# A change to a kernel

A Trainium2 kernel in raw Bass. Each change is traced through the code before it is run; then its result is given, and at the end why.

## The inputs

From the reference program:

~~~python
kernel_name = 'mk_adaln_ffn_d1_seqx_r8_5de5d0'
~~~

The reference program's inputs, by name, type and shape:

~~~text
x: float32 [32, 32, 256]
cond_2048: float32 [32, 256]
L0_cond_ada_w: float32 [256, 1536]
L0_cond_ada_b: float32 [1536]
L0_cond_qkv_w: float32 [256, 6144]
L0_cond_qkv_b: float32 [6144]
L0_cond_out_w: float32 [2048, 256]
L0_cond_out_b: float32 [256]
L0_cond_ffn_w1: float32 [256, 1024]
L0_cond_ffn_b1: float32 [1024]
L0_cond_ffn_w2: float32 [1024, 256]
L0_cond_ffn_b2: float32 [256]
L0_ffn_w1: float32 [1024, 256]
L0_ffn_g1: float32 [256]
L0_ffn_w2: float32 [1024, 256]
L0_ffn_g2: float32 [256]
L0_ffn_w3: float32 [256, 1024]
L0_ffn_g3: float32 [1024]
~~~

## The kernel

This version passes the check below. Parts that the changes do not touch are left out, as marked.

~~~python
from contextlib import ExitStack
import concourse.bass as bass
from concourse import mybir
F32 = mybir.dt.float32
F32R = mybir.dt.float32r
BF16 = mybir.dt.bfloat16
F16 = mybir.dt.float16
FP8 = mybir.dt.float8e4
ALU = mybir.AluOpType
ACT = mybir.ActivationFunctionType
AX = mybir.AxisListType
P = 128
# ... lines 13 to 42 left out
def adaln_bitffn(nc, x, cond, ada_w, ada_b, qkv_w, qkv_b, out_w, out_b, ffn_w1, ffn_b1, ffn_w2, ffn_b2,
# ... lines 44 to 54 left out
    MLP = ffn_w1.shape[1]
    MT = MLP // P
# ... lines 57 to 59 left out
    NQ = T // QT
# ... lines 61 to 86 left out
    with ExitStack() as ctx:
# ... lines 88 to 190 left out
        late_h = [at(f"late_h{t}", [P, MLP], F32, floor.where["w_hi0"] + 4 * MLP * t)[:, :] for t in range(2)]
# ... lines 192 to 195 left out
        late_xg = at("late_xg", [P, 2, 2, D], F32, floor.where["wo_lo0"])
        late_hqt = [at(f"late_hqt{i}", [P, MT, P], BF16, floor.where["wo_hi0"] + 2 * MLP * i) for i in range(2)]
        ada_w_sb = work[:, 0:KD * 6 * D].rearrange("p (k c) -> p k c", k=KD)
        tern_stage = [work[:, 0:2 * MLP], work[:, 2 * MLP:4 * MLP], stage[:, 0:2 * MLP]]
        f1_stage = stage[:, SLOT:SLOT + 2 * MLP].rearrange("p (k c) -> p k c", k=KD)
        f2_stage = work[:, 0:2 * MLP].rearrange("p (m c) -> p m c", m=MT)
        wo_stage = stage[:, WO:].rearrange("p (h d) -> p h d", h=HG)
        gate_rows = gate1[0:NB, :, :].rearrange("p a b -> p (a b)")
        gate_bias = xa[0:NB, :, :].rearrange("p a b -> p (a b)")
        cond_rows = scores[0:NB, :, :].rearrange("p a b -> p (a b)")
        bias_rows = v_sb[0:NBIAS, 0, 0:P]
        proj_banks, att_banks, wide_banks = [ctx.enter_context(nc.psum_tensor(name, [P, 2, 512], F32))
                                             for name in ("proj_banks", "att_banks", "wide_banks")]
        proj_bank, att_bank, wide_bank = [[pair[:, i, :] for i in range(2)] for pair in (proj_banks, att_banks, wide_banks)]
        out_bank, turn_bank = [ctx.enter_context(nc.psum_tensor(name, [P, 512], F32)) for name in ("out_bank", "turn_bank")]
        packed = proj_bank[0][:, 0:2 * HG * TB]
        def att_pairs(u):
            return att_banks, (proj_banks if u == NU - 1 else wide_banks)
        def att_from(u, p):
            return att_pairs(u)[p][:, :, 0:2 * HG * TB].rearrange("p j (a c) -> p j a c", c=TB)
        def att_to(split, p):
# ... lines 217 to 223 stand in the diff
        ident_made = sem("ident_made")
        const_made = sem("const_made")
        ident_h_made = sem("ident_h_made")
        cond_in = sem("cond_in")
        bias_in = sem("bias_in")
        ada2_in = sem("ada2_in")
        gate_bias_in = sem("gate_bias_in")
        rows_in = sem("rows_in")
        g3_in = sem("g3_in")
        g_scaled = sem("g_scaled")
        wo_in = sem("wo_in")
        vw_in = sem("vw_in")
        f1_in = sem("f1_in")
        f2_in = sem("f2_in")
        gates_out = sem("gates_out")
        gate1_in = sem("gate1_in")
        gate2_in = sem("gate2_in")
        turned0 = sem("turned0")
        cols_made = sem("cols_made")
        ada_mm = sem("ada_mm")
        ada_made = sem("ada_made")
# ... lines 245 to 303 left out
        x2_lo_made = sem("x2_lo_made")
# ... lines 305 to 307 left out
        h_lo_made = sem("h_lo_made")
        h_lo_dve = sem("h_lo_dve")
        ffn2_mm = sem("ffn2_mm")
# ... lines 311 to 317 left out
        q_rounded = sem("q_rounded")
        deq_made = sem("deq_made")
# ... lines 320 to 324 left out
        hsq_ready = sem("hsq_ready")
        hms_ready = sem("hms_ready")
        hrms_ready = sem("hrms_ready")
        h_weighted = sem("h_weighted")
        hq_scaled = sem("hq_scaled")
# ... lines 330 to 469 left out
        def _(pe):
            def three_pass(dst, pairs, start=True, stop=True, late=None):
# ... lines 472 to 474 left out
                seq = hi + (left_lo + right_lo if late is not None and late[0] == "rhs" else right_lo + left_lo)
                for i, (l, r) in enumerate(seq):
                    if late is not None and i == 2 * len(pairs):
                        pe.wait_ge(late[1], late[2])
                    mm = pe.matmul(dst, l, r, start=start and i == 0, stop=stop and i == len(seq) - 1)
                return mm
            def qk_unit(u, h, late=None):
# ... lines 482 to 492 left out
                for s in range(2):
                    cols = [slice(c * CH + (s * KD + k) * HW + r * P, c * CH + (s * KD + k) * HW + (r + 1) * P)
                            for k in range(KD)]
                    mm = three_pass(proj_bank[h % 2][:, s * QT:(s + 1) * QT],
                                    [(hi[:, cols[k]], lo[:, cols[k]], x1_hi[:, Q, k, :], x1_lo[:, Q, k, :])
                                     for k in range(KD)], late=late if s == 0 else None)
# ... lines 499 to 503 left out
            def v_unit(u, t):
# ... lines 505 to 511 left out
                three_pass(proj_bank[t][:, :],
# ... lines 513 to 553 left out
            def out_proj(u, t):
# ... lines 555 to 563 left out
                three_pass(out_bank[:, t * D:(t + 1) * D],
                           [(at_hi[:, t, h, :], at_lo[:, t, h, :], wo_hi[g % 2][:, h, :], wo_lo[g % 2][:, h, :])
                            for h in range(HG)], start=(j == 0 and t == 0), stop=(j == 1 and t == 1),
                           late=("lhsT", at_lo_made, 2 * u + 2) if t == 0 else None).then_inc(out_mm, 1)
# ... lines 568 to 602 left out
            def tern_turn(p):
# ... lines 604 to 609 left out
                for b in range(2):
                    dst = wide_bank[b][:, :].bitcast(F16)
# ... lines 612 to 624 left out
            def end_x2_turn(b, t):
                pe.wait_ge(xn2_ready, 2 * b + t + 1)
                pe.wait_ge(at_lo_made, 2 * NU)
                for k in range(KD):
                    mm = pe.transpose(att_bank[t][:, k * P:(k + 1) * P], xn2[:, t, k * P:(k + 1) * P], ident[:, :])
                mm.then_inc(x2_turned, 1)
            def ffn1(b, tiles, banks=wide_bank, end=False):
                if tiles[0] == 0:
                    pe.wait_ge(f1_lo_made, KD)
                    pe.wait_ge(x2_hi_made, b + (2 if end else 1))
                    if end:
                        pe.wait_ge(x2_scaled, b + 2)
                    elif b >= 1:
                        pe.wait_ge(h_ready, 4 * b)
                for m in tiles:
                    pair = m // 2
                    if m % 2 == 0 and pair >= 2:
                        pe.wait_ge(gelu_done, MT * b + 2 * (pair - 1))
                    cols = slice(m * P, (m + 1) * P)
                    mm = three_pass(banks[pair % 2][:, (m % 2) * QT:(m % 2 + 1) * QT],
                                    [(f1_hi[:, k, cols], f1_lo[:, k, cols], x1_hi[:, b, k, :], x1_lo[:, b, k, :])
                                     for k in range(KD)],
                                    late=("rhs", x2_lo_made, b + (2 if end else 1)) if m == 0 else None)
                    if m % 2 == 1:
                        mm.then_inc(ffn1_mm, 1)
            def ffn2(b, t):
                if t == 0:
# ... lines 652 to 670 stand in the diff
                                    [(h_hi[:, m, tok], h_lo[:, m, tok], f2_hi[:, m, :], f2_lo[:, m, :])
                                     for m in (2 * j, 2 * j + 1)], start=(j == 0 and t == 0),
                                    stop=(j == last and t == 1),
                                    late=("lhsT", *low) if t == 0 else None)
                    if j == last:
                        mm.then_inc(ffn2_mm, 1)
            def q_turn(b, t, bank=turn_bank, xg=xg):
                pe.wait_ge(q_rounded, 2 * (2 * b + t + 1))
                pe.wait_ge(ffn2_read, b + 1)
                if b == NQ - 2 and t == 0:
                    pe.wait_ge(hq_kept, 2 * b)
                if t == 1:
                    pe.wait_ge(q_kept, 2 * b + 1)
                dst = bank[:, t * D:(t + 1) * D].bitcast(F16)
                for i in range(2):
                    for k in range(KD):
                        mm = pe.transpose(dst[:, (i * KD + k) * P:(i * KD + k + 1) * P],
                                          rounded(xg[:, t, i, k * P:(k + 1) * P]), ident_h[:, :])
                mm.then_inc(q_turned, 1)
            def z_product(b, t, c, banks=wide_bank):
                if c == 0:
                    pe.wait_ge(q_kept, 2 * b + t + 1)
                if b < NQ - 2 and 2 * t + c > 0:
                    pe.wait_ge(h_ready, 4 * b + 2 * t + c)
                for i in range(2):
                    for k in range(KD):
                        mm = pe.matmul(banks[i][:, :], qt_bf[:, b, t, i * KD + k, :], w12t[:, i, k, c * MC:(c + 1) * MC],
                                       start=(k == 0), stop=(k == KD - 1))
                mm.then_inc(z_mm, 1)
            def end_z(i):
                b, t, c = END_Z[i]
                earlier = [j for j in range(i) if end_z_banks[j] is end_z_banks[i]]
                if earlier:
                    pe.wait_ge(h_ready, 4 * (NQ - 2) + earlier[-1] + 1)
                elif end_z_banks[i] is wide_bank:
                    pe.wait_ge(out_ready, 2 * (NQ - 2))
                elif end_z_banks[i] is att_bank:
                    pe.wait_ge(gelu_done, MT * NQ)
                else:
                    pe.wait_ge(at_lo_made, 2 * NU)
                z_product(b, t, c, end_z_banks[i])
# ... lines 712 to 732 left out
            def last_of_pair(a, b, t):
                pe.wait_ge(gelu_done, MT * b + 6)
                last_product(a, t, wide_bank[0], slice(t * D, (t + 1) * D), hqt_bf[a][t])
            def keep_running(n):
                for i in range(n):
                    pe.matmul(att_bank[1][:, 0:P], ident[:, :], ident[:, :], start=True, stop=True)
# ... lines 739 to 741 left out
            for k in range(KD):
                mm = pe.transpose(proj_bank[0][:, k * NB:(k + 1) * NB], cond_rows[:, k * P:(k + 1) * P], ident[0:NB, 0:NB])
# ... lines 744 to 746 left out
            ada_cols(proj_bank[1], 0, ada1_in)
            pe.wait_ge(bias_in, 48)
            pe.transpose(att_bank[0][:, 0:NBIAS], bias_rows, ident[0:NBIAS, 0:NBIAS]).then_inc(turned0, 1)
# ... lines 750 to 777 left out
            for q in range(NQ):
                u, b, a = HALF + 2 * q, q - 1, q - 2
                for h in range(HG):
                    qk_unit(u, h)
                v_unit(u, 0)
                attend(u - 1)
                if a >= 0:
                    q_turn(a, 0)
                v_unit(u, 1)
                if a < 0:
                    score(u)
                out_proj(u - 1, 0)
                if a >= 0:
                    pe.wait_ge(at_lo_made, 2 * u)
                    z_product(a, 0, 0)
                    q_turn(a, 1)
                    score(u)
                out_proj(u - 1, 1)
                if a >= 0:
                    z_product(a, 0, 1)
                u = u + 1
                qk_unit(u, 0)
# ... lines 800 to 808 stand in the diff
                v_unit(u, 0)
                attend(u - 1)
                v_unit(u, 1)
                score(u)
                out_proj(u - 1, 0)
                if u < NU - 1:
                    if b >= 0:
                        pe.wait_ge(at_lo_made, 2 * u)
                        ffn1(b, range(MT))
                    if a >= 0:
# ... lines 819 to 830 stand in the diff
            ffn1(a, range(0, 2))
            attend(NU - 1)
            ffn1(a, range(2, 4))
            hq_turn(a - 1, 0, h_tiles[0])
            for t in range(2):
                out_proj(NU - 1, t)
            ffn1(a, range(4, 6))
            hq_turn(a - 1, 1, h_tiles[1])
# ... lines 839 to 858 stand in the diff
            end_z(5)
            q_turn(b, 1, out_bank)
            end_z(6)
            end_z(7)
            half_cols = (hqt_bf[b][0], late_hqt[1])
            def end_last(t):
                pe.wait_ge(h_ready, 4 * b + 2)
                last_product(a, t, end_last_bank[0][t], slice(0, D), (late_hqt[0], hqt_bf[a][0])[t])
            def half_turn(t, i):
                if t == 0:
                    pe.wait_ge(late_rounded, 2 + i + 1)
                else:
                    pe.wait_ge(hq_rounded, 2 * (NQ - 2) + i + 1)
                if t == 0 and i == 0:
                    pe.wait_ge(q_kept, 2 * NQ)
                else:
                    pe.wait_ge(h_ready, 4 * b + 3 + t)
                for m in range(MT // 2):
                    c0 = (i * MT // 2 + m) * P
                    mm = pe.transpose(end_half_bank[t][i][:, 0:D].bitcast(F16)[:, m * P:(m + 1) * P],
# ... lines 879 to 890 left out
            hq_turn(a, 0, late_h[0])
            end_last(0)
            hq_turn(a, 1, late_h[1])
# ... lines 894 to 903 left out
        def _(dve):
# ... lines 905 to 995 left out
            def keep_v(u, t):
# ... lines 997 to 1002 left out
                dve.tensor_tensor(v_sb[:, t, :], proj_bank[t][:, :], bv_row[:, u % 2, :], ALU.add).then_inc(v_kept, 1)
# ... lines 1004 to 1062 left out
            def x2_low(b, n, src=x2, tok=slice(0, QT)):
                dve.wait_ge(x2_hi_made, n)
                dve.tensor_tensor(x1_lo[:, b, :, tok], src[:, :, tok], x1_hi[:, b, :, tok].bitcast(F32),
                                  ALU.subtract).then_inc(x2_lo_made, 1)
            def end_x2_scale(b):
                d4 = [late_x2[:, :, t * P:(t + 1) * P].rearrange("p k (b t) -> p k b t", b=BPT) for t in range(2)]
                for t in range(2):
                    dve.wait_ge(x2_turned, b + t + 1)
                    s4 = att_bank[t][:, 0:KD * P].rearrange("p (k b t) -> p k b t", k=KD, b=BPT)
# ... lines 1072 to 1081 left out
            def h_high(b, j):
                dve.wait_ge(gelu_done, MT * b + 2 * j + 2)
                dve.tensor_copy(h_hi[:, 2 * j:2 * j + 2, :], hf(2 * j, 2)).then_inc(h_hi_made, 1)
            def ffn_residual(b, bank=turn_bank, xa=xa, gate=gate2):
                dve.wait_ge(bias_made, b + 1)
                dve.wait_ge(ffn2_mm, 2 * b + 2)
# ... lines 1088 to 1095 left out
            def quantise_amax(t, xg=xg):
                return steps.up(dve.tensor_reduce(amax[:, t, :], xg[:, t], AX.X, ALU.max, apply_absolute_value=True))
            def quantise_round(b, t, maxima, xg=xg):
                ffn_after(maxima)
                n = steps.up(dve.reciprocal(qrec[:, t, :], amax[:, t, :]))
                dve.wait_ge(rms_ready, 2 * b + t + 1)
                ffn_after(n)
                n = steps.up(dve.tensor_scalar(qscale[:, t, :], qrec[:, t, :], 127.0, rms[:, t:t + 1], ALU.mult, ALU.min))
                ffn_after(n)
                for i in range(2):
                    dve.tensor_scalar(xg[:, t, i, :], xg[:, t, i, :], qscale[:, t, i:i + 1], ROUND, ALU.mult,
                                      ALU.add).then_inc(q_rounded, 1)
            def quantise_deq(b, t):
# ... lines 1109 to 1111 left out
                dve.scalar_tensor_tensor(deq[:, b % 2, t, :], qmax[:, t, :], 0.5 / 127.0 / QUANT_CAP, alpha[:, 0:2], ALU.mult,
                                         ALU.mult).then_inc(deq_made, 1)
            def hidden(b, t, c, banks=wide_bank, h=h_tiles):
                cols = slice(c * MC, (c + 1) * MC)
                dve.wait_ge(deq_made, 2 * b + t + 1)
                dve.wait_ge(silu_done, 4 * b + 2 * t + c + 1)
                dve.scalar_tensor_tensor(h[t][:, cols], banks[1][:, :], deq[:, b % 2, t, 1:2], swish[:, cols],
                                         ALU.mult, ALU.mult).then_inc(h_ready, 1)
            def weigh(h, g, dst):
                return steps.up(dve.tensor_tensor(dst, h, g, ALU.mult))
            def hidden_max(t, h):
                return steps.up(dve.tensor_reduce(hamax[:, t:t + 1], h, AX.X, ALU.max, apply_absolute_value=True))
            def hidden_scales(b, t, maximum):
                ffn_after(maximum)
                n = steps.up(dve.reciprocal(hqrec[:, t:t + 1], hamax[:, t:t + 1]))
                dve.wait_ge(hrms_ready, 2 * b + t + 1)
                ffn_after(n)
                return dve.tensor_scalar(hqscale[:, t:t + 1], hqrec[:, t:t + 1], 127.0, hrms[:, t:t + 1], ALU.mult, ALU.min)
# ... lines 1130 to 1138 left out
            def hidden_round(b, t, maximum):
                ffn_after(steps.up(hidden_scales(b, t, maximum)))
# ... lines 1141 to 1147 left out
            def outputs(b):
                dve.wait_ge(last_mm, 2 * b + 2)
                for t in range(2):
                    output(b, t, wide_bank[0][:, t * D:(t + 1) * D])
            dve.wait_ge(turned0, 1)
            dve.tensor_copy(cond_t[:, :, :].rearrange("p k b -> p (k b)"),
                            proj_bank[0][:, 0:KD * NB]).then_inc(cols_made, 1)
# ... lines 1155 to 1158 left out
            dve.tensor_copy(bias_cols[:, :], att_bank[0][:, 0:NBIAS]).then_inc(cols_made, 1)
            dve.wait_ge(cols_made, 2)
            ada_columns(0, proj_bank[1])
# ... lines 1162 to 1212 left out
            for q in range(NQ):
                u, b, a = HALF + 2 * q, q - 1, q - 2
                if a >= 0:
                    ffn_residual(a)
                    dve.wait_ge(g_scaled, 2)
                    weighed = [quantise_weigh(a, t) for t in range(2)]
                    for t in range(2):
                        ffn_after(weighed[t])
                        quantise_round(a, t, quantise_amax(t))
                    for t in range(2):
                        quantise_deq(a, t)
                if q == 0:
                    split_v(3)
                if a < 0:
                    keep_v(u, 0)
                for p in range(2):
                    at_low(u - 1, p)
                if a >= 0:
                    keep_v(u, 0)
                keep_v(u, 1)
                if a >= 0:
                    hidden(a, 0, 0)
                softmax_shift(u)
                if b >= 0:
# ... lines 1237 to 1250 stand in the diff
                if a >= 0:
                    weighed = hidden_weigh(a, 0)
                keep_v(u, 0)
                for p in range(2):
                    at_low(u - 1, p)
                keep_v(u, 1)
                if b >= 0:
                    x2_low(b, b + 1)
                softmax_shift(u)
                if a >= 0:
                    ffn_after(weighed)
                    maximum = hidden_max(0, h_tiles[0])
                softmax_norm(u)
                if a >= 0:
                    hidden_round(a, 0, maximum)
                    weighed = hidden_weigh(a, 1)
                if u == NU - 1:
                    for p in range(2):
                        at_low(u, p)
                if a >= 0:
                    ffn_after(weighed)
                    hidden_round(a, 1, hidden_max(1, h_tiles[1]))
                    if u < NU - 1:
                        outputs(a)
            a, b = NQ - 2, NQ - 1
            def h_low(b, j):
                m = slice(2 * j, 2 * j + 2)
                dve.wait_ge(h_hi_made, (MT // 2) * b + j + 1)
# ... lines 1279 to 1285 stand in the diff
            n = quantise_weigh(a, 0, xa, late_xg)
            ffn_after(n)
            maximum = quantise_amax(0, late_xg)
            h_high(b, 0)
            n = quantise_weigh(a, 1, xa, late_xg)
            h_low(b, 0)
            quantise_round(a, 0, maximum, late_xg)
            h_high(b, 1)
            h_low(b, 1)
            quantise_deq(a, 0)
# ... lines 1296 to 1323 stand in the diff
            for t in range(2):
                dve.wait_ge(h_ready, 4 * b + 2 * t + 2)
                n = weigh(h_tiles[t][:, half[1]], g3_row[:, half[1]], late_weighted[:, t, half[1]])
                dve.wait_ge(h_weighted, 3 + t)
                ffn_after(n)
                maximum = hidden_max(t, late_weighted[:, t, :])
                if t == 0:
                    dve.wait_ge(late_rounded, 1)
                    hidden_scales(b, t, maximum).then_inc(hq_scaled, 1)
                else:
                    dve.wait_ge(late_rounded, 2)
                    ffn_after(steps.up(hidden_scales(b, t, maximum)))
                    for i in range(2):
                        dve.tensor_scalar(late_weighted[:, t, half[i]], late_weighted[:, t, half[i]], hqscale[:, t:t + 1], ROUND,
                                          ALU.mult, ALU.add).then_inc(hq_rounded, 1)
                hidden_deq(b, t)
            for i, src in enumerate((*end_last_bank[0], *end_last_bank[1])):
                dve.wait_ge(last_mm, 2 * a + i + 1)
                output(a + i // 2, i % 2, src[:, 0:D])
        @block.scalar
        def _(act):
# ... lines 1345 to 1350 left out
            def keep_qk(u, h):
                act.wait_ge(projected, NPROJ * u + h + 1)
                for s, dst in enumerate((q_t, k_t)):
                    c = QKVB + s * H + group(u) * HG + h
                    act.activation(dst[:, h, :], proj_bank[h % 2][:, s * QT:(s + 1) * QT], ACT.Identity,
                                   bias=bias_cols[:, c:c + 1]).then_inc(qk_kept, 1)
# ... lines 1357 to 1379 left out
            def tern_keep(p, b):
                i = TERN_ORDER[p]
                act.wait_ge(tern_turned, 2 * p + b + 1)
                src = wide_bank[b][:, :].bitcast(F16)
                if i < 2:
                    act.copy(w12t[:, i, b, :], src, saturate=False).then_inc(tern_kept, 1)
                else:
                    act.copy(w3t[:, :, b * P:(b + 1) * P], src.rearrange("p (m c) -> p m c", m=MT),
                             saturate=False).then_inc(tern_kept, 1)
            def high_f1():
                act.wait_ge(f1_in, 16)
                act.wait_ge(abs_ready, 3)
                for k in range(KD):
                    act.copy(f1_hi[:, k, :], f1_stage[:, k, :]).then_inc(f1_hi_made, 1)
            def high_f2():
                act.wait_ge(f2_in, 16)
                act.wait_ge(tern_turned, 4)
                for j in range(2):
                    m = slice(j * MT // 2, (j + 1) * MT // 2)
                    act.copy(f2_hi[:, m, :], f2_stage[:, m, :]).then_inc(f2_hi_made, 1)
            def x2_high(b):
                act.wait_ge(x2_ready, b + 1)
                act.copy(x1_hi[:, b], x2).then_inc(x2_hi_made, 1)
            def gelu(b, pair, banks=wide_bank):
# ... lines 1404 to 1410 stand in the diff
                for m in (2 * pair, 2 * pair + 1):
                    act.activation(hf(m)[:, 0, :], banks[pair % 2][:, (m % 2) * QT:(m % 2 + 1) * QT], ACT.Gelu,
                                   bias=bias_cols[:, B1 + m:B1 + m + 1]).then_inc(gelu_done, 1)
            def h_high(b, j):
                act.wait_ge(gelu_done, MT * b + 2 * j + 2)
                if b >= 1:
                    act.wait_ge(ffn2_mm, 2 * b)
                act.copy(h_hi[:, 2 * j:2 * j + 2, :], hf(2 * j, 2)).then_inc(h_hi_made, 1)
            def square(b, t, xa=xa):
                act.wait_ge(xc_ready, b + 1)
                if 2 * b + t > 0:
                    act.wait_ge(sq_ready, 2 * b + t)
                if b > 0:
                    act.wait_ge(hsq_ready, 2 * min(b, NQ - 2))
                act.activation(dump[:, 0:D], xa[:, t, :], ACT.Square, accum_out=sq_sum[:, t:t + 1]).then_inc(sq_ready, 1)
            def scale_rows():
                act.wait_ge(rows_in, 16 * 4)
                act.activation(g12_row[:, :, :], g12_row[:, :, :], ACT.Copy, scale=QUANT_CAP).then_inc(g_scaled, 1)
                act.wait_ge(g3_in, 16)
                act.activation(g3_row[:, :], g3_row[:, :], ACT.Copy, scale=QUANT_CAP).then_inc(g_scaled, 1)
            def keep_q(b, t, bank=turn_bank):
                act.wait_ge(q_turned, 2 * b + t + 1)
                act.activation(qt_bf[:, b, t, :, :], bank[:, t * D:(t + 1) * D].bitcast(F16).rearrange(
                    "p (j t) -> p j t", j=2 * KD), ACT.Copy, bias=-ROWS).then_inc(q_kept, 1)
            def silu(b, t, c, banks=wide_bank):
                n = 4 * b + 2 * t + c
                act.wait_ge(deq_made, 2 * b + t + 1)
                act.wait_ge(z_mm, n + 1)
# ... lines 1439 to 1445 stand in the diff
                act.wait_ge(h_ready, 4 * b + 2 * t + 2)
# ... lines 1447 to 1452 stand in the diff
                act.activation(dst, bank[:, :].bitcast(F16).rearrange("p (m t) -> p m t", m=MT), ACT.Copy,
                               bias=-ROWS).then_inc(hq_kept, 1)
            act.wait_ge(ident_made, 2)
            load_table(ACT.Exp)
            act.wait_ge(cols_made, 2)
            for u in range(HALF):
                if u > 0:
                    exponent(u - 1)
                for h in range(HG):
                    keep_qk(u, h)
                    if u - 1 in TERN_UNITS and h < 2:
                        tern_keep(TERN_UNITS.index(u - 1), h)
                if u > 0:
                    for t in range(2):
                        at_high(u - 1, t)
                if u == 0:
                    high_wo(0)
                if u == 1:
                    high_wo(1)
                    tern_abs(0)
# ... lines 1473 to 1480 left out
                    act.activation(alpha[:, :], ratio[:, :, 0], ACT.Ln).then_inc(ln_done, 1)
                    load_table(ACT.Exp)
                if u in (2, 4, 6):
                    acc_keep(u // 2 - 1)
            exponent(HALF - 1)
            for q in range(NQ):
                u, b, a = HALF + 2 * q, q - 1, q - 2
                for h in range(HG):
                    keep_qk(u, h)
                    if a >= 0 and h == 0:
                        for t in range(2):
                            square(a, t)
                if q == 0:
                    high_wo(2)
                if a >= 0:
                    load_table(ACT.Silu)
                for p in range(2):
                    at_high(u - 1, p)
                if a >= 0:
                    keep_q(a, 0)
# ... lines 1501 to 1507 stand in the diff
                    acc_keep(NQ - 1)
# ... lines 1509 to 1518 stand in the diff
                if a >= 0:
                    square_hidden(a, 0)
                if q == 0:
                    high_wo(3)
                for p in range(2):
                    at_high(u - 1, p)
                if b >= 0:
                    x2_high(b)
                if a >= 0:
                    square_hidden(a, 1)
                exponent(u)
                if b < 0:
                    high_f2()
                    scale_rows()
                else:
                    load_table(ACT.Gelu)
                    gelu(b, 0)
                    h_high(b, 0)
                    if u == NU - 1:
                        for p in range(2):
                            at_high(u, p)
                    gelu(b, 1)
                    h_high(b, 1)
# ... lines 1542 to 1550 stand in the diff
                    h_high(b, 3)
                    if 0 <= a and u < NU - 1:
                        keep_hq(a, 1, hqt_bf[a][1], att_bank[0])
            a, b = NQ - 2, NQ - 1
            gelu(b, 0, end_ffn1_bank)
            square(a, 0)
            gelu(b, 1, end_ffn1_bank)
            square(a, 1)
            gelu(b, 2, end_ffn1_bank)
            act.wait_ge(h_hi_made, (MT // 2) * b + 2)
            h_high(b, 2)
            gelu(b, 3, end_ffn1_bank)
            h_high(b, 3)
            keep_q(a, 0)
            load_table(ACT.Silu)
            silu(a, 0, 0, end_z_banks[0])
            keep_q(a, 1)
            silu(a, 0, 1, end_z_banks[1])
            silu(a, 1, 0, end_z_banks[2])
            for t in range(2):
                square(b, t, late_xa)
# ... lines 1572 to 1581 stand in the diff
                               bias=round_col[:, :]).then_inc(late_rounded, 1)
            def keep_half(t, i):
                act.wait_ge(half_turned, 2 * t + i + 1)
# ... lines 1585 to 1594 stand in the diff
            for i in range(2):
                cols = slice(i * MC, (i + 1) * MC)
                late_round(3, late_weighted[:, 0, cols], 0)
            keep_hq(a, 1, hqt_bf[a][0])
            for t in range(2):
                for i in range(2):
                    keep_half(t, i)
        @block.gpsimd
        def _(pool):
            pool.memset(ident[:, :], 0.0).then_inc(ident_made, 1)
            pool.wait_ge(ident_made, 1)
            pool.affine_select(out=ident[:, :], in_=ident[:, :], compare_op=ALU.not_equal, fill=1.0, base=0,
                               pattern=[[-1, P]], channel_multiplier=1).then_inc(ident_made, 1)
            pool.memset(minus_half[:, :], -0.5).then_inc(const_made, 1)
            pool.memset(round_col[:, :], ROUND).then_inc(const_made, 1)
            pool.memset(ones[:, :], 1.0).then_inc(const_made, 1)
            pool.wait_ge(const_made, 3)
            def inv_sqrt(dst, src, made):
                pool.tensor_tensor(dst, src, minus_half[:, 0:src.shape[1]], ALU.pow).then_inc(made, 1)
            def x_rstd(i):
                pool.wait_ge(var_ready, 2 * i + 2)
# ... lines 1616 to 1654 left out
            def x2_rstd(b):
                pool.wait_ge(var2_ready, 2 * b + 2)
                pool.tensor_scalar(var_eps2[:, :], mv2[:, :, 1], LN_EPS, None, ALU.add).then_inc(eps_added, 1)
                pool.wait_ge(eps_added, NQ + b + 1)
                inv_sqrt(rstd2[:, :], var_eps2[:, :], rstd2_ready)
# ... lines 1660 to 1669 left out
            def h_low(b, j):
                m = slice(2 * j, 2 * j + 2)
                pool.wait_ge(h_hi_made, (MT // 2) * b + j + 1)
                pool.tensor_tensor(h_lo[:, m, :], hf(2 * j, 2), h_hi[:, m, :].bitcast(F32), ALU.subtract).then_inc(h_lo_made, 1)
            def rms_of(b, t):
                if b > 0:
                    pool.wait_ge(deq_made, 2 * b + t - 1)
# ... lines 1677 to 1681 left out
            def hidden_rms(b, t):
                if b > 0:
                    pool.wait_ge(hdeq_made, 2 * b + t - 1)
                pool.wait_ge(hsq_ready, 2 * b + t + 1)
                pool.tensor_scalar(hmean_sq[:, t:t + 1], hsq_sum[:, t:t + 1], 1.0 / MLP, RMS_EPS, ALU.mult,
                                   ALU.add).then_inc(hms_ready, 1)
                pool.wait_ge(hms_ready, 2 * b + t + 1)
                inv_sqrt(hrms[:, t:t + 1], hmean_sq[:, t:t + 1], hrms_ready)
# ... lines 1690 to 1702 left out
            accumulate(1)
            low_f1()
            low_half(2, 0)
            low_half(2, 1)
            accumulate(2)
            low_v(2)
            low_half(3, 0)
            low_half(3, 1)
            low_wo(2)
            low_v(3)
            accumulate(3)
            low_wo(3)
            low_f2()
            for q in range(1, NQ):
                b, a = q - 1, q - 2
                if a >= 0:
                    for t in range(2):
                        rms_of(a, t)
                gate_bias(b)
                x2_rstd(b)
                ffn_bias(b)
# ... lines 1724 to 1732 stand in the diff
                pool.wait_ge(hsq_ready, 2 * a + t + 1)
                pool.tensor_tensor(late_h[t], late_h[t], g3_row[:, :], ALU.mult).then_inc(h_weighted, 1)
            def end_weigh_half(t):
# ... lines 1736 to 1741 stand in the diff
            rms_of(a, 1)
            h_low(b, 2)
# ... lines 1744 to 1753 stand in the diff
            hidden_rms(b, 0)
            end_weigh_half(1)
            hidden_rms(b, 1)
_INS = ["x", "cond_2048", "L0_cond_ada_w", "L0_cond_ada_b", "L0_cond_qkv_w", "L0_cond_qkv_b", "L0_cond_out_w",
        "L0_cond_out_b", "L0_cond_ffn_w1", "L0_cond_ffn_b1", "L0_cond_ffn_w2", "L0_cond_ffn_b2", "L0_ffn_w1",
        "L0_ffn_g1", "L0_ffn_w2", "L0_ffn_g2", "L0_ffn_w3", "L0_ffn_g3"]
_OUT = ((32, 32, 256), "float32")
def kernel(**inputs):
    import numpy as np
    import concourse.bacc as bacc
    from concourse.bass_utils import run_bass_kernel_spmd
    nc = bacc.Bacc("TRN2", target_bir_lowering=False, num_devices=1)
    arrays, args = {}, []
    for name in _INS:
        a = np.ascontiguousarray(inputs[name])
        arrays[f"in_{name}"] = a
        args.append(nc.dram_tensor(f"in_{name}", a.shape, mybir.dt.from_np(a.dtype), kind="ExternalInput").ap())
    shape, dtype = _OUT
    args.append(nc.dram_tensor("out_0", shape, mybir.dt.from_np(np.dtype(dtype)), kind="ExternalOutput").ap())
    adaln_bitffn(nc, *args)
    r = run_bass_kernel_spmd(nc, [arrays], core_ids=[0])
    return r.results[0]["out_0"]
~~~

## The check

Each version is built for the chip and then run in the instruction-level simulator with its race detector on. The run must end, and the outputs must be finite and agree with the reference within bounds. A version can fail by a data race, a semaphore race, a deadlock, NaN or inf, wrong values, a read of memory that it has not written, or a refusal by the build. The simulator fills memory that was never written with NaN and refuses most reads of bytes that still belong to an earlier tile.

## Change 1, to the kernel above

~~~diff
--- before.py
+++ after.py
@@ -217,7 +217,7 @@
             return split[:, :, :, 2 * p * TB:2 * (p + 1) * TB].rearrange("p t h (j c) -> p j (t h) c", j=2)
         side = wide_bank[1]
         END_Z = [(b, t, c) for b in (NQ - 2, NQ - 1) for t in range(2) for c in range(2)]
-        end_z_banks = (proj_bank, att_bank, proj_bank, att_bank, proj_bank, att_bank, wide_bank, proj_bank)
+        end_z_banks = (proj_bank, att_bank, proj_bank, wide_bank, att_bank, proj_bank, wide_bank, proj_bank)
         end_ffn1_bank = (att_bank[1], att_bank[0])
         end_half_bank = ((out_bank, wide_bank[0]), proj_bank)
         end_last_bank = (att_bank, (wide_bank[1], turn_bank))
@@ -652,19 +652,22 @@
                     pe.wait_ge(f2_lo_made, 2)
                     pe.wait_ge(x2_scaled, b + 1)
                     pe.wait_ge(h_hi_made, (MT // 2) * (b + 1))
+                    if b == NQ - 2:
+                        pe.wait_ge(h_lo_dve, 2)
                     if b >= 1:
                         pe.wait_ge(hq_kept, 2 * b if b == NQ - 2 else 2 * b - 1)
                 tok = slice(t * P, (t + 1) * P)
                 three_pass(turn_bank[:, t * D:(t + 1) * D],
                            [(h_hi[:, m, tok], h_lo[:, m, tok], f2_hi[:, m, :], f2_lo[:, m, :])
                             for m in range(MT)],
-                           late=("lhsT", h_lo_made, (MT // 2) * (b + 1)) if t == 0 else None).then_inc(ffn2_mm, 1)
+                           late=("lhsT", h_lo_made, (MT // 2) * (b + 1) - (2 if b == NQ - 2 else 0)) if t == 0 else None,
+                           ).then_inc(ffn2_mm, 1)
             def end_ffn2(b, j):
                 last = MT // 2 - 1
                 if j == 0:
                     pe.wait_ge(out_read, NQ)
                 pe.wait_ge(h_hi_made, (MT // 2) * b + j + 1)
-                low = (h_lo_dve, j + 1) if j < 2 else (h_lo_made, (MT // 2) * b + j - 1)
+                low = (h_lo_dve, 2 + j + 1) if j < 2 else (h_lo_made, (MT // 2) * b - 2 + j - 1)
                 for t in range(2):
                     tok = slice(t * P, (t + 1) * P)
                     mm = three_pass(out_bank[:, t * D:(t + 1) * D],
@@ -800,9 +803,9 @@
                 if a >= 0:
                     z_product(a, 1, 0)
                 qk_unit(u, 1)
+                if a >= 0:
+                    z_product(a, 1, 1)
                 qk_unit(u, 2)
-                if a >= 0:
-                    z_product(a, 1, 1)
                 if b >= 0:
                     x2_turn(b)
                 qk_unit(u, 3)
@@ -819,12 +822,14 @@
                         hq_turn(a, 0, h_tiles[0])
                     out_proj(u - 1, 1)
                     if a >= 0:
+                        last_of_pair(a, b, 0)
                         hq_turn(a, 1, h_tiles[1], att_bank[0])
-                    for t in range(2):
-                        if a >= 0:
-                            last_of_pair(a, b, t)
-                        if b >= 0:
-                            ffn2(b, t)
+                    if b >= 0:
+                        ffn2(b, 0)
+                    if a >= 0:
+                        last_of_pair(a, b, 1)
+                    if b >= 0:
+                        ffn2(b, 1)
             a, b = NQ - 2, NQ - 1
             out_proj(NU - 2, 1)
             pe.wait_ge(at_lo_made, 2 * (NU - 1))
@@ -839,20 +844,20 @@
             ffn1(a, range(6, MT))
             for t in range(2):
                 last_of_pair(a - 1, a, t)
+            ffn2(a, 0)
             for t in range(2):
                 end_x2_turn(b, t)
-            for t in range(2):
-                ffn2(a, t)
+            ffn2(a, 1)
             ffn1(b, range(MT), end_ffn1_bank, True)
             end_ffn2(b, 0)
             q_turn(a, 0, turn_bank, late_xg)
             end_ffn2(b, 1)
             end_z(0)
-            end_ffn2(b, 2)
             q_turn(a, 1, turn_bank, late_xg)
             end_z(1)
+            end_ffn2(b, 2)
+            end_z(2)
             end_ffn2(b, 3)
-            end_z(2)
             end_z(3)
             q_turn(b, 0, out_bank)
             end_z(4)
@@ -1237,14 +1242,15 @@
                     residual(b)
                 if a >= 0:
                     hidden(a, 0, 1)
-                    hidden(a, 1, 0)
                 if b >= 0:
                     residual_stats(b)
+                if a >= 0:
+                    hidden(a, 1, 0)
                 u = u + 1
-                if a >= 0:
-                    hidden(a, 1, 1)
                 if b >= 0:
                     x2_norm(b)
+                if a >= 0:
+                    hidden(a, 1, 1)
                 softmax_norm(u - 1)
                 if b >= 0:
                     x2_scale(b)
@@ -1279,7 +1285,9 @@
                 dve.tensor_tensor(h_lo[:, m, :], hf(2 * j, 2), h_hi[:, m, :].bitcast(F32), ALU.subtract).then_inc(h_lo_dve, 1)
             residual(b, late_xa)
             residual_stats(b, late_xa)
+            h_low(a, 2)
             x2_norm(b, late_xa)
+            h_low(a, 3)
             end_x2_scale(b)
             outputs(a - 1)
             ffn_residual(a)
@@ -1296,28 +1304,27 @@
             ffn_after(n)
             quantise_round(a, 1, quantise_amax(1, late_xg), late_xg)
             quantise_deq(a, 1)
-            for c in range(2):
-                hidden(a, 0, c, end_z_banks[c], late_h)
+            for i in range(3):
+                hidden(a, i // 2, i % 2, end_z_banks[i], late_h)
             ffn_residual(b, out_bank, late_xa, gate1)
             n = quantise_weigh(b, 0, late_xa)
             ffn_after(n)
-            maximum = quantise_amax(0)
-            hidden(a, 1, 0, end_z_banks[2], late_h)
-            quantise_round(b, 0, maximum)
+            quantise_round(b, 0, quantise_amax(0))
             quantise_deq(b, 0)
             n = quantise_weigh(b, 1, late_xa)
+            hidden(a, 1, 1, end_z_banks[3], late_h)
             ffn_after(n)
             quantise_round(b, 1, quantise_amax(1))
             quantise_deq(b, 1)
-            hidden(a, 1, 1, end_z_banks[3], late_h)
+            hidden(b, 0, 0, end_z_banks[4])
+            hidden(b, 0, 1, end_z_banks[5])
             dve.wait_ge(h_weighted, 1)
-            hidden_scales(a, 0, hidden_max(0, late_h[0])).then_inc(hq_scaled, 1)
-            for c in range(2):
-                hidden(b, 0, c, end_z_banks[4 + c])
+            n = hidden_max(0, late_h[0])
+            hidden(b, 1, 0, end_z_banks[6])
+            hidden(b, 1, 1, end_z_banks[7])
+            hidden_scales(a, 0, n).then_inc(hq_scaled, 1)
             dve.wait_ge(h_weighted, 2)
             hidden_scales(a, 1, hidden_max(1, late_h[1])).then_inc(hq_scaled, 1)
-            for c in range(2):
-                hidden(b, 1, c, end_z_banks[6 + c])
             for t in range(2):
                 hidden_deq(a, t)
             half = [slice(i * MC, (i + 1) * MC) for i in range(2)]
@@ -1404,7 +1411,9 @@
                 if pair == 0:
                     act.wait_ge(f2_lo_made, 2)
                     if b >= 1:
-                        act.wait_ge(h_lo_made, (MT // 2) * b)
+                        act.wait_ge(h_lo_made, (MT // 2) * b - (2 if b == NQ - 1 else 0))
+                    if b == NQ - 1:
+                        act.wait_ge(h_lo_dve, 2)
                 if pair == 2 and 1 <= b < NQ - 1:
                     act.wait_ge(h_ready, 4 * b)
                 act.wait_ge(ffn1_mm, (MT // 2) * b + pair + 1)
@@ -1439,7 +1448,7 @@
                 if n >= 2:
                     act.wait_ge(h_ready, n - 1)
                 if b == NQ - 2 and t == 0:
-                    act.wait_ge(h_lo_made, (MT // 2) * NQ - 2)
+                    act.wait_ge(h_lo_made, (MT // 2) * NQ - 4)
                 act.activation(swish[:, c * MC:(c + 1) * MC], banks[0][:, :], ACT.Silu,
                                scale=deq[:, b % 2, t, 0:1]).then_inc(silu_done, 1)
             def square_hidden(b, t, h=h_tiles):
@@ -1447,6 +1456,8 @@
                 act.wait_ge(sq_ready, 2 * NQ if b == NQ - 2 else 2 * b + 2)
                 if 2 * b + t > 0:
                     act.wait_ge(hsq_ready, 2 * b + t)
+                if b > 0:
+                    act.wait_ge(hms_ready, 2 * b + t - 1)
                 act.activation(dump, h[t], ACT.Square, accum_out=hsq_sum[:, t:t + 1]).then_inc(hsq_ready, 1)
             def keep_hq(b, t, dst, bank=turn_bank):
                 act.wait_ge(hq_turned, 2 * b + t + 1)
@@ -1501,7 +1512,6 @@
                     silu(a, 0, 0)
                     keep_q(a, 1)
                     silu(a, 0, 1)
-                    silu(a, 1, 0)
                 else:
                     exponent(u)
                 if q == 0:
@@ -1509,10 +1519,11 @@
                 u = u + 1
                 keep_qk(u, 0)
                 if a >= 0:
+                    silu(a, 1, 0)
+                keep_qk(u, 1)
+                if a >= 0:
                     silu(a, 1, 1)
                     load_table(ACT.Exp)
-                keep_qk(u, 1)
-                if a >= 0:
                     exponent(u - 1)
                 keep_qk(u, 2)
                 keep_qk(u, 3)
@@ -1542,9 +1553,9 @@
                     if u == NU - 1:
                         keep_hq(a, 0, hqt_bf[a][0])
                     gelu(b, 2)
+                    h_high(b, 2)
                     if u == NU - 1:
                         keep_hq(a, 1, hqt_bf[a][1])
-                    h_high(b, 2)
                     gelu(b, 3)
                     if 0 <= a and u < NU - 1:
                         keep_hq(a, 0, hqt_bf[a][0])
@@ -1572,10 +1583,12 @@
             silu(a, 1, 1, end_z_banks[3])
             square_hidden(a, 0, late_h)
             keep_q(b, 0, out_bank)
+            silu(b, 0, 0, end_z_banks[4])
+            silu(b, 0, 1, end_z_banks[5])
             square_hidden(a, 1, late_h)
-            silu(b, 0, 0, end_z_banks[4])
             keep_q(b, 1, out_bank)
-            silu(b, 0, 1, end_z_banks[5])
+            silu(b, 1, 0, end_z_banks[6])
+            silu(b, 1, 1, end_z_banks[7])
             def late_round(n, rows, t):
                 act.wait_ge(hq_scaled, n)
                 act.activation(rows, rows, ACT.Identity, scale=hqscale[:, t:t + 1],
@@ -1585,10 +1598,8 @@
                 act.activation((hqt_bf[b][0], late_hqt[1])[t][:, i * MT // 2:(i + 1) * MT // 2, :],
                                end_half_bank[t][i][:, 0:D].bitcast(F16).rearrange("p (m t) -> p m t", m=MT // 2), ACT.Copy,
                                bias=-ROWS).then_inc(half_kept, 1)
+            square_hidden(b, 0)
             late_round(1, late_h[0], 0)
-            square_hidden(b, 0)
-            silu(b, 1, 0, end_z_banks[6])
-            silu(b, 1, 1, end_z_banks[7])
             late_round(2, late_h[1], 1)
             keep_hq(a, 0, late_hqt[0][:, :, :])
             square_hidden(b, 1)
@@ -1724,9 +1735,7 @@
                 if a >= 0:
                     for t in range(2):
                         hidden_rms(a, t)
-                for j in range(MT // 2):
-                    if b == NQ - 2 and j == 2:
-                        x2_rstd(NQ - 1)
+                for j in range(MT // 2 if b < NQ - 2 else 2):
                     h_low(b, j)
             a, b = NQ - 2, NQ - 1
             def end_weigh_hidden(t):
@@ -1736,6 +1745,8 @@
                 pool.wait_ge(h_ready, 4 * b + 2 * t + 1)
                 pool.tensor_tensor(late_weighted[:, t, 0:MC], h_tiles[t][:, 0:MC], g3_row[:, 0:MC],
                                    ALU.mult).then_inc(h_weighted, 1)
+            x2_rstd(b)
+            pool.wait_ge(x2_lo_made, b + 2)
             gate_bias(b, gate1, late_gb)
             ffn_bias(b, late_xa, late_gb)
             rms_of(a, 0)
@@ -1744,10 +1755,10 @@
             h_low(b, 3)
             rms_of(b, 0)
             rms_of(b, 1)
+            hidden_rms(a, 0)
             pool.wait_ge(g_scaled, 2)
-            pool.wait_ge(q_rounded, 4 * NQ)
+            pool.wait_ge(deq_made, 2 * NQ)
             end_weigh_hidden(0)
-            hidden_rms(a, 0)
             end_weigh_hidden(1)
             hidden_rms(a, 1)
             end_weigh_half(0)
~~~

### Trace

1. The hunks in diff order.
   - `end_z_banks`: z3 goes att→wide, z4 proj→att, z5 att→proj.
   - `ffn2`/`end_ffn2`: new counts on `h_lo_dve` and `h_lo_made`.
   - PE middle loop: `z_product(a,1,1)` goes before `qk_unit(u,2)`.
   - PE pair loop: `last_of_pair`, `hq_turn` and `ffn2` are interleaved anew.
   - PE end: `ffn2(a,0)` comes before `end_x2_turn`; `end_ffn2(b,2)` comes after `end_z(1)`, and `end_z(2)` before `end_ffn2(b,3)`.
   - DVE loop: `hidden(a,1,0)` and `hidden(a,1,1)` come later.
   - DVE end: `h_low(a,2)` and `h_low(a,3)` are added, and the `hidden` calls and scales are reordered.
   - ACT: gelu and silu counts, an `hms_ready` wait in `square_hidden`, and a new order of silu, `keep_hq`, `square_hidden` and `late_round`.
   - Pool: two `h_low` calls for b=NQ-2; `x2_rstd(NQ-1)` moved; a wait on `x2_lo_made`; `hidden_rms(a,0)` earlier; `q_rounded` replaced by `deq_made`.

2. Sizes. The output is 32x32x256, so T=1024 and D=256. With four `end_ffn2` steps and `Q` groups as used, MT=8, KD=2 and MC=512. NQ=4 fits QT=256, since two 128-token tiles make a QT. The end then has a=2, b=3.

3. `h_lo` counts. Pool gives b=0: 4, b=1: 8, b=2: j=0,1 → 10, b=3: j=2,3 → 12. DVE gives (2,2)→1, (2,3)→2, (3,0)→3, (3,1)→4.
   - `ffn2(2)` waits `h_lo_dve` 2 and `h_lo_made` 12-2=10.
   - `end_ffn2` waits 3 and 4, then 12-2+1=11 and 12.
   - Gelu of b=3 waits 10 and 2. The first silu of a waits 16-4=12.

   Every number matches its producer, and each semaphore has one incrementing engine.

4. Does DVE `h_low(2,2)` overwrite `h_lo` that PE still reads for b=1? It waits `h_hi_made` 4*2+3=11. ACT's `h_high(2,·)` waits `ffn2_mm` 4, which is both products of b=1. Closed. The later overwrite of `hf` by `gelu(3,0)` waits for both low counters. `h_hi` is rewritten by DVE only after `ffn_residual(a)` waits `ffn2_mm` 6, and PE had waited for both low counters before that product.

5. Is there a cycle around `ffn2(a,0)`? PE needs `h_lo_dve` 2. DVE reaches `h_low(2,3)` after `residual(3)`, the stats, `h_low(2,2)` and `x2_norm(3)`.
   - `x2_norm` needs Pool's `x2_rstd(3)`, now after Pool's `h_low(2,1)` and before Pool's new wait.
   - `h_low(2,3)` needs `h_hi_made` 12 from ACT's `h_high(2,3)`. Its gelu needs `ffn1(a, range(6,MT))`, issued on PE before `ffn2(a,0)`.
   - ACT's `keep_hq(1,1)` needs `hq_turn(a-1,1)`, also earlier on PE.

   Pool then waits `x2_lo_made` 5. Three x2 quarters give 3, and the `ffn1` end wait of b+2=5 shows the end gives two more. They follow `end_x2_turn`, which follows `ffn2(a,0)`, and nothing in that chain needs later Pool work in the printed lines. Lines 1072 to 1081 are left out. No cycle.

6. Middle loop, q=3, a=1. PE: `qk_unit(u,0)`, z(1,0), `qk_unit(u,1)`, z(1,1), `qk_unit(u,2)`. z(1,1) waits `h_ready` 4+3=7, which is `hidden(1,1,0)`. DVE does it after `residual_stats(b)`. Its silu follows ACT's `keep_qk(u,0)`, whose product PE has issued. `keep_qk(u,1)` needs only `qk_unit(u,1)`, issued before z(1,1). `hidden(1,1,1)` follows `x2_norm(b)`, which needs Pool's `x2_rstd(b)`, and `exponent(u-1)` comes after the silu as `softmax_norm` needs. It drains.

7. Pair loop, a=0, b=1. `last_of_pair(0,1,0)` waits `gelu_done` 14, so pair 2 has left `wide_bank[0]`, while pair 3 is in `wide_bank[1]`. The `hqt_bf` it reads comes from `keep_hq(0,0)`, fed by `hq_turn(0,0)`, issued earlier. `keep_hq(0,1)` comes after it on ACT and needs the next PE turn. `ffn2(1,0)` goes to `turn_bank` and last products to `wide_bank[0]`, so the interleaving opens no two groups in one bank. `last_product`'s own waits are left out.

8. End z banks, with `earlier` recomputed:
   - z0 proj waits `at_lo_made`; z1 att waits `gelu_done` 32; z2 proj waits `h_ready` 9.
   - z3 wide waits `out_ready` 4.
   - z4 att waits 10, z5 proj 11, z6 wide 12, z7 proj 14.

   Could z3 meet `outputs(1)` or `gelu(2,3)` in wide? `out_ready` 4 stands for outputs of quarters 0 and 1. `gelu(2,3)` fed `ffn2(2)`, which `h_hi_made` 12 covers. `hidden` waits `silu_done`, so each `h_ready` count proves both bank halves are read. The Trainium skill's PSUM page makes any two engines on one bank and quadrant a collision, and these waits exclude it.

9. Later users of those banks. `end_last` on att waits `h_ready` 14; att's last z is now z4, finished at 13. Half 0,1 on `wide_bank[0]` waits 15, which is z6. Halves of t=1 on proj wait 16, which is z7. Closed.

10. End order, for deadlock. PE: z0, q_turn(2,1), z1, ffn2 j=2, z2, ffn2 j=3, z3, q_turn(3,0), z4, z5, q_turn(3,1), z6, z7. DVE runs `hidden` 9, 10, 11 before `ffn_residual(3)`. z2 needs only 9, and silu for 11 needs z2, so j=3 follows and `ffn2_mm` reaches 8. ACT's squares of b come after silu(2,1,0), as required. `silu(3,0,1)` waits `h_ready` 12, which is `hidden(2,1,1)`, placed before `quantise_round(3,1)`; its silu precedes `keep_q(3,0)`. `silu(3,1,0)` waits 13 and `silu(3,1,1)` waits 14. DVE supplies them before `hidden(3,1,·)`. Between stands `h_weighted` 1: Pool needs `hsq_ready` 5 and `deq_made` 8, both from earlier DVE and ACT work. `late_round(1)` needs `hq_scaled` 1, issued after `hidden(3,1,1)`, whose silu ACT has already passed. It drains.

11. Does `square_hidden(3,0)`, now ahead of `late_round(1)`, clobber `hsq_sum[:,0]` before Pool reads it? New wait `hms_ready` 2*3-1=5 is `hidden_rms(2,0)` done; t=1 waits 6. For a=1 it waits 1 and 2, satisfied in the previous quarter. No Pool step up to those counts needs the waiting square. `hidden_rms(3,0)` waits `hdeq_made` 5, so `hrms` is held until used.

12. `hidden_max(0, late_h[0])` is held in `n` across two `hidden` calls. They do not touch `steps` or `hamax`, and `hidden_scales` still waits with `ffn_after`, so the read-after-write hazard that the Trainium skill's VectorE page warns of is covered. Swish: silu n waits `h_ready` n-1, the reader of the same half, in every new order.

13. Pool's `deq_made` 8 in place of `q_rounded` 16: the following multiply touches `late_h` and `g3_row`, guarded by `hsq_ready` and `g_scaled`. `end_weigh_half` writes `late_weighted`, whose address is left out, and its `h_ready` wait is unchanged. `late_h[1]` is also written earlier than before. `floor.where` neighbours in lines 192 to 195 are left out, a residual risk only.

14. Weighing. No printed line gives a fault. The riskiest new access is z3 in `wide_bank` after the previous quarter's outputs, closed by `pe.wait_ge(out_ready, 2 * (NQ - 2))`. Next is the `hsq_sum` overwrite, closed by the new `hms_ready` wait. The remaining risk is an unseen alias. The forecast is a pass.

Verdict before the run: it passes the check (chance of passing: 84 in 100).

### Result

The version passed the check. It also gave the right result on a Trainium2 chip.

## Why change 1 passed

A near version failed with a data race:

~~~text
RaceCondition: Single-core race (core 0)
WRITE(hsq_sum_114) without proper synchronization with prior op READ(hsq_sum_114) which is Pool instruction #103, but this WRITE is only synchronized with Pool instructions through #102.
Prior Instruction I-5821 :  PL TensorScalarPtr wait:S[hsq_ready]>=5 out=[dt.float32@hmean_sq_115_set:[[2, 128], [1, 1]]] in=[dt.float32@hsq_sum_114_set:[[2, 128], [1, 1]], 0.0009765625, 0.00000001] op0=AluOpType.mult reverse0=False op1=AluOpType.add reverse1=False apply_transpose=False is_tensor_scalar_addr=False is_scalar_tensor_tensor=False is_tensor_tensor_scan=False negate_second_output=False  update:S[hms_ready]++1
[cut]
~~~

From that version to this one:

~~~diff
--- before.py
+++ after.py
@@ -1457,4 +1457,6 @@
                 if 2 * b + t > 0:
                     act.wait_ge(hsq_ready, 2 * b + t)
+                if b > 0:
+                    act.wait_ge(hms_ready, 2 * b + t - 1)
                 act.activation(dump, h[t], ACT.Square, accum_out=hsq_sum[:, t:t + 1]).then_inc(hsq_ready, 1)
             def keep_hq(b, t, dst, bank=turn_bank):
~~~

The easiest place to break is the `hsq_sum` column that ACT writes and Pool reads. In the old order `late_round(1, late_h[0], 0)` stood before `square_hidden(b, 0)`. It waits `hq_scaled` 1, which DVE raises in `hidden_scales(a, 0, ...)` after `hrms_ready` 5, and Pool raises that only after its mean step. So ACT's later write of column 0 followed Pool's read.

The change puts `square_hidden(b, 0)` first, and its waits on `h_ready`, `sq_ready` and `hsq_ready` do not follow Pool's read. The new `act.wait_ge(hms_ready, 2 * b + t - 1)` restores the order: b=3, t=0 gives 5, the increment of `hidden_rms(2, 0)`.

The near version lacks only that wait. Its message names the read: I-5821, Pool #103, waiting `hsq_ready` >= 5 and raising `hms_ready`. 5 = 2*2+0+1, so it is `hidden_rms(2, 0)`. The message as cut does not print the writer. The two versions differ only in `square_hidden`, and the next write of column 0 after that read is `square_hidden(3, 0)`. The rule, from the message, is that a write must be synchronised with the earlier read of the same bytes on another engine. The Trainium skill's overview likewise calls unsynchronised access by two engines a real hazard. The near version was not run on a chip in what is printed.

The trace in hindsight. The forecast was right. Step 11 decided it: it asked whether `square_hidden(3,0)`, moved before `late_round(1)`, overwrites `hsq_sum` too early, and closed it with `hms_ready` 5, exactly the pair in the near message. Step 14 ranked z3 in `wide_bank` above it; the near run shows the `hsq_sum` wait is a needed one, while z3 without its `out_ready` wait is not run. Steps 5, 7 and 13 leaned on left-out lines (the end of `end_x2_scale`, the waits in `last_product`, the address of `late_weighted`); the passing run shows no fault there in the simulator, and the chip gave the right result.

To carry over. When an instruction that overwrites a small reused buffer moves ahead of one that waits, trace whether that wait was the only link to the other engine's last read, and if it was, require another wait that follows that read, such as a direct one on that reader's increment.
